# A change to a kernel

A Trainium2 kernel in Tile. Each change is traced through the code before it is run; then its result is given, and at the end why.

## The reference

~~~python
import numpy as np
import jax
import jax.numpy as jnp
def _softmax(x, axis=-1):
    return jax.nn.softmax(x, axis=axis)
def _gelu(x):
    return jax.nn.gelu(x, approximate=True)
def _silu(x):
    return jax.nn.silu(x)
def _sigmoid(x):
    return jax.nn.sigmoid(x)
def _layernorm(x, axis=-1, eps=1e-05):
    m = jnp.mean(x, axis=axis, keepdims=True)
    v = jnp.var(x, axis=axis, keepdims=True)
    return (x - m) / jnp.sqrt(v + eps)
def _scatter_add(tgt, idx, src, axis=0):
    return tgt.at[idx].add(src)
def _segment_sum(src, seg, n):
    return jax.ops.segment_sum(src, seg, n)
kernel_name = 'mk_adaln_ffn_d1_seqx_r2_178a76'
def setup_inputs(seed: int=0):
    np.random.seed(seed)
    _w = jnp.asarray
    def _rec_inputs():
        import jax
        import jax.numpy as jnp
        _rk = jax.random.key(seed)
        x = -0.000125 + 0.9999 * jax.random.normal(jax.random.fold_in(_rk, 1), (2, 2048, 512), jnp.float32)
        _lenS = 2048 - jax.random.randint(jax.random.fold_in(_rk, 7), (2,), 0, max(1, 2048 // 4) + 1, jnp.int32)
        _lenS2 = 2048 - jax.random.randint(jax.random.fold_in(_rk, 8), (2,), 0, max(1, 2048 // 4) + 1, jnp.int32)
        cond_1024 = 0.00513981 + 1.0024 * jax.random.normal(jax.random.fold_in(_rk, 11), (2, 512), jnp.float32)
        return (x, cond_1024)
    x, cond_1024 = _rec_inputs()
    def _L0_cond_setup():
        import jax, jax.numpy as jnp
        import numpy as np
        IN_FEATURES = 512
        OUT_FEATURES = 512
        BATCH = 32
        SEQ = 512
        EPS = 1e-08
        key = jax.random.key(seed)
        k1, k2, k3 = jax.random.split(key, 3)
        Efou = jax.random.normal(k1, (BATCH, SEQ, IN_FEATURES), dtype=jnp.float32)
        y = jax.random.normal(k2, (BATCH, IN_FEATURES), dtype=jnp.float32)
        weight = jax.random.normal(k3, (IN_FEATURES, OUT_FEATURES), dtype=jnp.float32)
        return {'Efou': Efou, 'y': y, 'weight': weight}
    _L0_cond_all = _L0_cond_setup()
    _L0_cond_in = {k: v for k, v in _L0_cond_all.items() if k in ('weight',)}
    del _L0_cond_all
    def _L0_ffn_setup():
        import jax, jax.numpy as jnp
        import numpy as np
        D_MODEL = 512
        HIDDEN = 2048
        N_ROUTING = 2
        key = jax.random.key(seed)
        ks = jax.random.split(key, 10)
        s = 0.02
        x = jax.random.normal(ks[0], (4, 2048, D_MODEL), dtype=jnp.float32)
        gate_w = jax.random.normal(ks[1], (N_ROUTING, D_MODEL), dtype=jnp.float32) * s
        w1 = jax.random.normal(ks[2], (N_ROUTING, D_MODEL, HIDDEN), dtype=jnp.float32) * s
        b1 = jax.random.normal(ks[3], (N_ROUTING, HIDDEN), dtype=jnp.float32) * s
        w2 = jax.random.normal(ks[4], (N_ROUTING, HIDDEN, D_MODEL), dtype=jnp.float32) * s
        b2 = jax.random.normal(ks[5], (N_ROUTING, D_MODEL), dtype=jnp.float32) * s
        sw1 = jax.random.normal(ks[6], (D_MODEL, HIDDEN), dtype=jnp.float32) * s
        sb1 = jax.random.normal(ks[7], (HIDDEN,), dtype=jnp.float32) * s
        sw2 = jax.random.normal(ks[8], (HIDDEN, D_MODEL), dtype=jnp.float32) * s
        sb2 = jax.random.normal(ks[9], (D_MODEL,), dtype=jnp.float32) * s
        return {'x': x, 'gate_w': gate_w, 'w1': w1, 'b1': b1, 'w2': w2, 'b2': b2, 'sw1': sw1, 'sb1': sb1, 'sw2': sw2, 'sb2': sb2}
    _L0_ffn_all = _L0_ffn_setup()
    _L0_ffn_in = {k: v for k, v in _L0_ffn_all.items() if k in ('gate_w', 'w1', 'b1', 'w2', 'b2', 'sw1', 'sb1', 'sw2', 'sb2')}
    del _L0_ffn_all
    return {'x': x, 'cond_1024': cond_1024, 'L0_cond_weight': _L0_cond_in['weight'], 'L0_ffn_gate_w': _L0_ffn_in['gate_w'], 'L0_ffn_w1': _L0_ffn_in['w1'], 'L0_ffn_b1': _L0_ffn_in['b1'], 'L0_ffn_w2': _L0_ffn_in['w2'], 'L0_ffn_b2': _L0_ffn_in['b2'], 'L0_ffn_sw1': _L0_ffn_in['sw1'], 'L0_ffn_sb1': _L0_ffn_in['sb1'], 'L0_ffn_sw2': _L0_ffn_in['sw2'], 'L0_ffn_sb2': _L0_ffn_in['sb2']}
def reference(x, cond_1024, L0_cond_weight, L0_ffn_gate_w, L0_ffn_w1, L0_ffn_b1, L0_ffn_w2, L0_ffn_b2, L0_ffn_sw1, L0_ffn_sb1, L0_ffn_sw2, L0_ffn_sb2):
    import jax
    import jax.numpy as jnp
    def _L0_cond_ref(Efou, y, weight):
        import jax, jax.numpy as jnp
        import numpy as np
        IN_FEATURES = 512
        OUT_FEATURES = 512
        BATCH = 32
        SEQ = 512
        EPS = 1e-08
        scale = 1.0 / np.sqrt(np.float32(weight.shape[0]))
        ys = y * scale
        d = jax.lax.rsqrt(jnp.einsum('bi,io->bo', ys * ys, weight * weight) + EPS)
        out = jnp.einsum('bsi,io->bso', Efou * ys[:, None, :], weight) * d[:, None, :]
        return out
    def _L0_ffn_ref(x, gate_w, w1, b1, w2, b2, sw1, sb1, sw2, sb2):
        import jax, jax.numpy as jnp
        import numpy as np
        D_MODEL = 512
        HIDDEN = 2048
        N_ROUTING = 2
        B, S, D = x.shape
        xf = x.reshape(-1, D)
        gate_scores = xf @ gate_w.T
        gate_probs = jax.nn.softmax(gate_scores, axis=-1)
        top1 = jnp.argmax(gate_probs, axis=-1)
        one_hot = jax.nn.one_hot(top1, N_ROUTING, dtype=xf.dtype)
        masked = xf[None, :, :] * one_hot.T[:, :, None]
        h = jax.nn.relu(jnp.einsum('end,edh->enh', masked, w1) + b1[:, None, :])
        expert_out = jnp.einsum('enh,ehd->end', h, w2) + b2[:, None, :]
        routing_output = expert_out.sum(axis=0)
        shared = jax.nn.relu(xf @ sw1 + sb1) @ sw2 + sb2
        return (routing_output + shared).reshape(B, S, D)
    x = x + _L0_ffn_ref(_L0_cond_ref(x, cond_1024, L0_cond_weight), L0_ffn_gate_w, L0_ffn_w1, L0_ffn_b1, L0_ffn_w2, L0_ffn_b2, L0_ffn_sw1, L0_ffn_sb1, L0_ffn_sw2, L0_ffn_sb2)
    return x
_drawn_inputs = setup_inputs
def setup_inputs(seed=0):
    import zlib
    import numpy as np
    out = dict(_drawn_inputs(seed))
    spreads = {}
    factors = {'L0_ffn_b1': 3.619, 'L0_ffn_sb1': 4.866, 'L0_ffn_sb2': 3.102}
    for name, (base, spread) in spreads.items():
        noise = np.random.default_rng([zlib.crc32(name.encode()), seed]).standard_normal(out[name].shape)
        drawn = base * np.exp(spread * noise) if base else spread * noise
        out[name] = jnp.asarray(drawn.astype(out[name].dtype))
    for name, factor in factors.items():
        out[name] = (out[name] * factor).astype(out[name].dtype)
    return out
~~~

## The kernel

This version passes the check below. Parts that the changes do not touch are left out, as marked.

~~~python
import math
from contextlib import ExitStack
import concourse.bass as bass
import concourse.tile as tile
from concourse import mybir
from concourse.bass import ts
from concourse._compat import with_exitstack
F32 = mybir.dt.float32
I32 = mybir.dt.int32
AF = mybir.ActivationFunctionType
ALU = mybir.AluOpType
@with_exitstack
# ... lines 13 to 27 left out
):
    nc = tc.nc
    P = 128
    D, N = xT.shape
    B = condT.shape[2]
    E = gate.shape[0]
    H = sw1.shape[1]
    assert E == 2
    KD = D // P
    K2 = KD // 2
    T = 512
    NT = N // T
    TPB = NT // B
    NB = N // P
    HC = H // P
    H2 = HC // 2
    GC = 4
    NG = H // (GC * P)
    U = 2 * T
    NU = N // U
    NLARGE = NU - 1
# ... lines 49 to 57 left out
    add, sub = ALU.add, ALU.subtract
    ctx.enter_context(tc.manual_schedule())
    box = {}
    const = ctx.enter_context(tc.tile_pool(name="const", bufs=1))
    wpool = ctx.enter_context(tc.tile_pool(name="wpool", bufs=3))
    work = ctx.enter_context(tc.tile_pool(name="work", bufs=1))
    dram = ctx.enter_context(tc.tile_pool(name="dram", bufs=1, space=bass.MemoryType.DRAM))
    psum = ctx.enter_context(tc.tile_pool(name="psum", bufs=4, space=bass.MemoryType.PSUM))
    def bank(tag, name):
        return psum.tile([P, T], F32, tag=tag, name=name)
    def io(name, shape=None):
        return work.tile(shape or [P, D], F32, tag="io", name=name, bufs=4)
    zs_all = work.tile([P, 7, K2, T], F32, tag="zs", name="zs_all")
    B11, T1, T2, T4, B21, B22, B12 = range(7)
    def zslot(i, W=T):
        return zs_all[:, i].rearrange("p k w -> p (k w)")[:, : K2 * W].rearrange("p (k w) -> p k w", k=K2)
    zD = dram.tile([N + P, D], F32, name="zD")
    zTD = [dram.tile([P, KD, U], F32, name=f"zTD{u}") for u in range(NU)]
# ... lines 76 to 85 stand in the diff
    zeroC = dram.tile([E, P, KD], F32, name="zeroC")
    cond_sb = const.tile([P, KD, B], F32, name="cond_sb")
    nc.sync.dma_start(cond_sb, condT)
    cw_sb = wpool.tile([P, KD, D], F32, tag="w2", name="cw_sb")
    cw_v = cw.rearrange("(k p) o -> p k o", p=P)
    xT_v = xT.rearrange("(k p) n -> p k n", p=P)
    xt = {}
    def load_xT(u):
        xt[u] = work.tile([P, KD, U], F32, tag=f"h{u % 2}", name=f"xt{u}")
        for t in range(2):
            nc.sync.dma_start(xt[u][:, :, ts(t, T)], xT_v[:, :, u * U + t * T : u * U + (t + 1) * T])
# ... lines 97 to 99 left out
    half = K2 * P
# ... lines 101 to 110 left out
    b2_sb = wpool.tile([P, D], F32, tag="w1", name="b2_sb")
    nc.scalar.dma_start(b2_sb[: E + 1, :], b2)
    load_xT(1)
    gate_sb = wpool.tile([P, E, D], F32, tag="w1", name="gate_sb")
    nc.sync.dma_start(gate_sb, gate.unsqueeze(0).to_broadcast([P, E, D]))
    idle = bank("pa", "idle")
    for _ in range(9):
# ... lines 118 to 124 left out
    before = const.tile([P, P], F32, name="before")
# ... lines 126 to 140 left out
    def sums(o, a11, a12, a21, a22):
        s1, s2, s3, s4 = o
        nc.vector.tensor_add(s1, a21, a22)
        nc.vector.tensor_sub(s2, s1, a11)
        nc.vector.tensor_sub(s3, a11, a21)
        nc.vector.tensor_sub(s4, a12, s2)
# ... lines 147 to 152 left out
        for part in parts:
# ... lines 154 to 161 left out
    cwS = {0: wpool.tile([P, 4, K2, K2 * P], F32, tag="w2", name="cwS0")}
    cw2 = wpool.tile([P, KD, D], F32, tag="w2", name="cw2")
    dd = const.tile([P, KD, B], F32, name="dd")
    bsum = const.tile([P, KD], F32, name="bsum")
    def modulation_parts():
# ... lines 167 to 186 left out
        nc.vector.tensor_scalar(nt, nt, -0.5, 1.5, ALU.mult, add)
        nc.vector.tensor_mul(dd, d0, nt)
        yield
        pb = bank("pa", "pb")
        for o in range(KD):
            nc.tensor.matmul(
                pb[:, o : o + 1], b2_sb[: E + 1, ts(o, P)], ones[: E + 1, :1], start=True, stop=True
            )
        nc.vector.tensor_copy(bsum, pb[:, :KD])
# ... lines 196 to 250 stand in the diff
    def zeros_add(e, q, r):
        if q == 0:
            part[e] = work.tile([P, D], F32, tag="zrow", name=f"part{e}", bufs=2)
        for i in range(4):
            s = rb1[:, e, i * H4 + q : i * H4 + q + 1]
            if q == 0 and i == 0:
                nc.vector.tensor_scalar_mul(part[e], r[:, i, :], s)
            else:
                nc.vector.scalar_tensor_tensor(part[e], r[:, i, :], s, part[e], ALU.mult, add)
        if q == H4 - 1:
            zero_late.append(lambda: zeros_end(e))
    def zeros_end(e):
        pc = bank("pa", f"pcr{e}")
        nc.tensor.matmul(pc[:1, :D], ones[:, :1], part[e], start=True, stop=True)
        row = io(f"crow{e}")
        nc.vector.tensor_copy(row[:1, :], pc[:1, :D])
        nc.gpsimd.dma_start(zeroR[1 - e].unsqueeze(0), row[:1, :])
        pc = bank("pa", f"pcc{e}")
        for o in range(KD):
            nc.tensor.matmul(pc[:, o : o + 1], part[e][:, ts(o, P)], ones[:, :1], start=True, stop=True)
# ... lines 271 to 296 stand in the diff
    score = const.tile([P, NB], F32, name="score")
    mask = const.tile([P, NB], F32, name="mask")
    zt = {}
    def rows_of(u, j, tag="pa"):
        pt = bank(tag, f"pt{u}_{j}")
        for k in range(KD):
            nc.tensor.transpose(pt[:, ts(k, P)], zt[u][:, k, ts(j, P)], ident)
        zr = io(f"zr{u}_{j}")
        nc.scalar.copy(zr, pt)
        junk = work.tile([P, D], F32, tag="zp", name=f"junk{u}_{j}")
        c = u * (U // P) + j
        nc.vector.scalar_tensor_tensor(
            junk, zr, 1.0, gdiff, ALU.mult, ALU.mult, accum_out=score[:, c : c + 1],
        )
        nc.gpsimd.dma_start(zD[ts(c, P), :], zr)
    def z_sums(W=T):
        z = [zslot(i, W) for i in range(7)]
        nc.vector.tensor_sub(z[T1], z[B12], z[B11])
# ... lines 315 to 320 stand in the diff
    lo, hi, t0, t1 = slice(0, K2), slice(K2, KD), slice(0, T), slice(T, U)
    def z_unit(u):
        b = u * U // (N // B)
        x_ = xt[u]
        z_ = zt[u] = work.tile([P, KD, U], F32, tag=f"h{2 + u % 2}", name=f"zt{u}")
        rows = list(range(U // P)) if u > 0 else []
        a11, a12, a21, a22 = halves(cws[:, b])
        s1, s2, s3, s4 = (cwS[b][:, i] for i in range(4))
        x11, x12, x21, x22 = x_[:, lo, t0], x_[:, lo, t1], x_[:, hi, t0], x_[:, hi, t1]
        x1, x2, x4 = (
            work.tile([P, K2, T], F32, tag=tag, name=f"x{i}_{u}", bufs=2)
            for i, tag in ((1, "cr"), (2, "cr"), (4, "cs"))
        )
        def product(tag, j, a, x, ps=None):
            start = ps is None
            if rows:
                rows_of(u - 1, rows.pop(0), "po" if j in (6, 7, 4, 3) else "pa")
            if start:
                ps = [bank(tag, f"z{j}_{u}_{i}") for i in range(K2)]
            for k in range(K2):
                for i in range(K2):
                    nc.tensor.matmul(
                        ps[i], a[:, k, ts(i, P)], x[:, k, :],
                        start=(start and k == 0), stop=(k == K2 - 1), skip_group_check=not start,
                    )
            return ps
        def temps(tag):
            return [work.tile([P, T], F32, tag=tag, name=f"z{tag}{u}_{i}", bufs=2) for i in range(K2)]
        def scaled(o, i, k):
            nc.scalar.mul(o, i, dd[:, k, b : b + 1])
        c1, u2, u3 = temps("s1"), temps("u2"), temps("u3")
        p1 = product("po", 1, a11, x11)
# ... lines 353 to 378 left out
        if u == 0:
            p5 = product("po", 5, s1, x1)
            next(modulation)
        p6 = product("pa", 6, s2, x2)
# ... lines 383 to 387 left out
        p7 = product("pa", 7, s3, x12)
# ... lines 389 to 403 left out
            cwS[1] = sums0(1, wpool.tile([P, 4, K2, K2 * P], F32, tag="w2", name="cwS1"))
        p4 = product("pa", 4, a22, x4)
# ... lines 406 to 419 left out
        w = wpool.tile([P, 14, P], F32, tag="w1", name=f"w1m_{c}")
# ... lines 421 to 424 left out
        def make():
            sums([w[:, 6 + 2 * i : 8 + 2 * i] for i in range(4)], w[:, 0:2], w[:, 2:4], a21, w[:, 4:6])
            nc.gpsimd.dma_start(s1S[0, c].rearrange("p s k h -> p (s k) h"), w[:, 6:14])
        return w, make
    first = []
# ... lines 430 to 444 left out
    def small(name, shape=None, dtype=F32):
        return const.tile(shape or [P, 1], dtype, name=name)
    def sort_parts():
# ... lines 448 to 451 left out
        r1 = small("r1", [P, NB])
# ... lines 453 to 499 left out
        def step(acc, r, at, by, name):
            jump = small(name, [P, NB])
            nc.vector.tensor_scalar(jump, r, at, by, ALU.is_ge, ALU.mult)
            nc.vector.tensor_add(acc, acc, jump)
# ... lines 504 to 536 left out
        lo = small("lo", [P, NB])
        nc.vector.tensor_copy(lo, lo_i)
        hi = small("hi", [P, NB])
# ... lines 540 to 571 left out
        yield
    sort = sort_parts()
    late = []
    def begin_late(n):
        for i in range(min(n, len(late))):
            if not isinstance(late[i], list):
                late[i] = [late[i]()]
    def run_late(n, ahead=2):
        begin_late(n)
        for _ in range(min(n, len(late))):
            late.pop(0)[0]()
        begin_late(ahead)
    def unit(name, W, src, bias, row, hooks, after):
# ... lines 585 to 591 stand in the diff
        Q = W // 2
        def quarter(x):
            return x.rearrange("p k w -> p (k w)").rearrange("p (c q) -> p c q", q=Q)
        places = [quarter(zslot(i, W)) for i in range(7)]
        class Operand:
            def __init__(self, x, at):
                left, right = slice(0, Q), slice(Q, W)
                b11, b12, b21, b22 = x[:, :H4, left], x[:, :H4, right], x[:, H4:, left], x[:, H4:, right]
                t1, t2, t4 = (places[i] for i in at[:3])
                t3 = places[at[3]] if len(at) > 3 else b12
                self.of = {"a11": b11, "S1": t1, "S2": t2, "S3": t3, "a22": t4, "a12": b21, "S4": b22}
                self.sums = [
                    lambda: nc.vector.tensor_sub(t1, b12, b11),
                    lambda: nc.vector.tensor_sub(t2, b22, t1),
                    lambda: nc.vector.tensor_sub(t3, b22, b12),
                    lambda: nc.vector.tensor_sub(t4, b21, t2),
# ... lines 608 to 671 stand in the diff
        o11, o12, o21, o22 = o_t[:, lo, t0], o_t[:, lo, t1], o_t[:, hi, t0], o_t[:, hi, t1]
        def at(name):
            for f in hooks.get(name, ()):
                f()
        left, right = slice(0, D // 2), slice(D // 2, D)
        def layer2_once():
            def product(tag, j, wsrc, h, ps=None):
                w = wpool.tile([P, H2, D // 2], F32, tag="w2", name=f"w2{name}_{j}")
                nc.sync.dma_start(w, wsrc)
                start = ps is None
                if start:
                    ps = [half_bank(tag, f"q{j}{name}_{i}") for i in range(K2)]
                for c in range(H2):
                    for i in range(K2):
                        nc.tensor.matmul(
                            ps[i], w[:, c, ts(i, P)], h[:, c, :],
                            start=(start and c == 0), stop=(c == H2 - 1), skip_group_check=not start,
                        )
                return ps
# ... lines 691 to 734 left out
            c1, c2 = (work.tile([P, K2, W], F32, tag="cr", name=f"c{i}{name}", bufs=2) for i in range(2))
# ... lines 736 to 756 left out
                t = wpool.tile([P, 4, H4, P], F32, tag="w2", name=f"w2{name}_{step}_0")
# ... lines 758 to 760 left out
                t = wpool.tile([P, 3 * H4 * P], F32, tag="w2", name=f"w2{name}_{step}_1")
# ... lines 762 to 768 left out
                def product(m, tag=None, ps=None):
                    start = ps is None
                    if start:
                        ps = bank(tag, f"{m}{name}_{step}")[:, :Q]
                    for c in range(H4):
                        nc.tensor.matmul(
                            ps, w[m][:, c, :], x.of[m][:, c, :],
                            start=(start and c == 0), stop=(c == H4 - 1), skip_group_check=not start,
                        )
                    return ps
                def more():
                    nonlocal n
                    n += 1
                    upto = -(-len(fill) * n // 7)
                    for f in fill[len(done) : upto]:
                        f()
                        done.append(f)
                    at(("n", step, n))
                def temp(tag):
                    return work.tile([P, Q], F32, tag=tag, name=f"{tag}{name}_{step}", bufs=2)
# ... lines 789 to 842 left out
        po = [bank("po", f"po{name}_{j}") for j in range(n // P)]
# ... lines 844 to 875 left out
    def hosted(name, zt, load, bias, after):
        W = 2 * P
        po = []
        ws = [load(0, W)]
        def step(c):
# ... lines 881 to 893 left out
            for i in range(2):
                hc = 2 * c + i
# ... lines 896 to 908 left out
        hooks = {("in", c): [lambda c=c: step(c)] for c in range(H2)}
        hooks.update({c: [lambda: box.pop(name)()] for c in range(H2)})
        return hooks
    def shared_after(u):
        def after(j):
# ... lines 914 to 916 left out
            def then(pt):
                nc.vector.tensor_add(xr, pt, xr)
                nc.gpsimd.dma_start(accD[ts(c, P), :], xr)
            return then
        return after
    def stored(a1, d1, name):
        def weights(c):
            w = wpool.tile([P, 14, P], F32, tag="w1", name=f"w1{name}_{c}")
            nc.sync.dma_start(w[:, 0:4, :], a1(c))
            nc.sync.dma_start(w[:, 4:6, :], a1(c + H2)[:, K2:, :])
            nc.sync.dma_start(w[:, 6:14, :], d1(c))
            return w, lambda: None
        return weights
    def shared_weights(u):
        return made if u == 0 else stored(
            shared_a1, lambda c: s1S[0, c].rearrange("p s k h -> p (s k) h"), f"s{u}"
        )
    def shared_src(u, ws):
        return (
            shared_weights(u),
            lambda i: sw2.rearrange("(i c p) d -> i p c d", p=P, i=2)[i],
# ... lines 938 to 943 stand in the diff
    def begin(k):
        ev = nc.values_load(
            box["tab"][:, k : k + 1], engines=(mybir.EngineType.SP,), min_val=0, max_val=E - 1,
            skip_runtime_bounds_check_because="a comparison's result, 0 or 1",
        )
        b1p = work.tile([P, HC], F32, tag="b1p", name=f"b1p{k}", bufs=3)
        nc.sync.dma_start(b1p, b1T[bass.ds(ev, 1), :, :].rearrange("e p c -> p (e c)"))
        if pieces[k][1] >= T:
            zero = work.tile([P, KD], F32, tag="zc", name=f"zc{k}", bufs=2)
            nc.sync.dma_start(zero, zeroC[bass.ds(ev, 1)].rearrange("e p k -> p (e k)"))
        else:
            zero = work.tile([P, D], F32, tag="zrow", name=f"zrow{k}", bufs=2)
# ... lines 956 to 968 left out
    def prepare_unit(k):
        s0, n = pieces[k]
        W = n // 2
        slots = {(0, 0): B11, (1, 0): B21, (1, 1): B22, (0, 1): B12}
        def m0():
            rows = []
            for i in range(2):
                t = work.tile([P, 2, D], F32, tag="cs", name=f"rows{k}_{i}", bufs=2)
                rows += [t[:, 0], t[:, 1]]
            rows += [work.tile([P, D], F32, tag="u3", name=f"row{k}_{i}", bufs=2) for i in range(2)]
            rows += [io(f"zr{k}_{j}") for j in range(2)]
            rows = rows[: n // P]
            for j, r in enumerate(rows):
                gather(r, s0 // P + j)
            box["rows"] = rows
# ... lines 984 to 994 stand in the diff
        def first():
            zt = tile_of()
            rows = [io(f"zr{k}_{j}") for j in range(n // P)]
            for j, r in enumerate(rows):
                gather(r, s0 // P + j)
            box[key] = zt, rows, begin(k)
        def second():
            zt, rows, _ = box[key]
            turn(f"{k}", rows, lambda q: zt[:, q, :n])
        return {at0: [first], at1: [second]}
    def zp_tile():
        return work.tile([P, KD, 2 * P], F32, tag="zp", name="zp")
    def merge(*ds):
        out = {}
        for d in ds:
            for k, v in d.items():
                out.setdefault(k, []).extend(v)
        return out
    def routed_after(k, zero=None):
        def after(j):
            c = pieces[k][0] // P + j
            at = bass.IndirectOffsetOnAxis(ap=box["idx"][:, c : c + 1], axis=0)
            ar = io(f"ar{c}")
            nc.gpsimd.indirect_dma_start(out=ar, out_offset=None, in_=accD[:, :], in_offset=at)
            if zero is not None:
                nc.vector.tensor_add(ar, ar, zero)
            def then(pt):
                nc.vector.tensor_add(ar, pt, ar)
                nc.gpsimd.indirect_dma_start(out=out[:, :], out_offset=at, in_=ar, in_offset=None)
            return then
        return after
    LARGE, HALF, SMALLS = NLARGE, NLARGE + 1, NLARGE + 2
    def sort_step():
# ... lines 1028 to 1056 stand in the diff
                0: [lambda: [rows_of(NU - 1, j) for j in range(4, U // P)]],
            })
        if u < NU - 1:
            hooks = merge(hooks, {
                ("n", 6, 7): [lambda: load_z(u + 1)],
                ("n", 4, 6): [lambda: z_sums()],
            })
        if u + 1 < NU:
            hooks = merge(hooks, first_weights(lambda: shared_weights(u + 1)))
        else:
            hooks = merge(hooks, next_routed(0), next_small(SMALLS))
        unit(f"s{u}", T, shared_src(u, box["ws"]), b1_sb[:, E, :], bsum, hooks, shared_after(u))
    def hosted_small(k):
        zp, _, (ev, b1s, zrow) = box["zp"]
        own = one_of(ev)
        def load(c, W):
            w = wpool.tile([P, KD * W + 2 * D], F32, tag="w2", name=f"ws{k}_{c}")
            nc.sync.dma_start(
                w[:, : KD * W].rearrange("p (k h) -> p k h", k=KD),
                w1[own, :, ts(c, W)].rearrange("e (k p) h -> p (e k) h", p=P),
            )
            nc.sync.dma_start(
                w[:, KD * W :].rearrange("p (c d) -> p c d", c=2),
                w2[own, ts(c, W), :].rearrange("e (c p) d -> p (e c) d", p=P),
            )
            return w
        return hosted(f"r{k}", zp[:, :, :P], load, b1s, routed_after(k, zrow))
    for k in range(NLARGE + 1):
        ev, b1p, zcol = box["b"]
        one = one_of(ev)
        src = (
            routed_weights(k, ev),
            lambda j: w2.rearrange("e (i c p) d -> e i p c d", p=P, i=2)[one, j].rearrange(
                "e p c d -> p (e c) d"
            ),
# ... lines 1092 to 1097 stand in the diff
        else:
            hooks = next_small(HALF, "m1", "m3")
        if k + 1 < NLARGE:
            hooks = merge(hooks, next_small(SMALLS + k + 1))
        unit(f"r{k}", pieces[k][1] // 2, src, b1p, zcol, hooks, routed_after(k))
    s0, n = pieces[HALF]
    zt, _, (ev, b1p, zrow) = box["zp"]
    one = one_of(ev)
    def load(g):
        at = 2 * (g % 3)
        a = zs_all[:, at : at + 2].rearrange("p s k w -> p (s k w)").rearrange("p (k h) -> p k h", k=KD)
        nc.sync.dma_start(a, w1[one, :, ts(g, GC * P)].rearrange("e (k p) h -> p (e k) h", p=P))
        c = wpool.tile([P, GC, D], F32, tag="w2", name=f"w2l_{g}")
        nc.sync.dma_start(c, w2[one, ts(g, GC * P), :].rearrange("e (c p) d -> p (e c) d", p=P))
        return a, c
    piece("l", zt, n, load, b1p, {}, routed_after(HALF, zrow))
    run_late(len(late))
def kernel(x, cond_1024, L0_cond_weight, L0_ffn_gate_w, L0_ffn_w1, L0_ffn_b1,
# ... lines 1116 to 1120 left out
    B, S, D = a["x"].shape
    P = 128
    KD = D // P
    E, H = a["L0_ffn_b1"].shape
# ... lines 1125 to 1143 left out
    for name, v in ins:
        v = np.ascontiguousarray(v)
        arrays[name] = v
        args.append(nc.dram_tensor(name, v.shape, mybir.dt.from_np(v.dtype), kind="ExternalInput").ap())
    args.append(nc.dram_tensor("out", (B * S + P, D), F32, kind="ExternalOutput").ap())
# ... lines 1149 to 1153 left out
~~~

## The check

Each version is built for the chip and then run in the instruction-level simulator with its race detector on. The run must end, and the outputs must be finite and agree with the reference within bounds. A version can fail by a data race, a semaphore race, a deadlock, NaN or inf, wrong values, a read of memory that it has not written, or a refusal by the build. The simulator fills memory that was never written with NaN and refuses most reads of bytes that still belong to an earlier tile. Tile gives a tile its slot at its first write; tiles of one tag take their slots in the order in which the code first writes them, while other ready work may be reordered; a deadlock over slots is found when the kernel is built.

## Change 1, to the kernel above

~~~diff
--- before.py
+++ after.py
@@ -76,10 +76,12 @@
     accD = dram.tile([N + P, D], F32, name="accD")
     s1S = dram.tile([1, H2, P, 4, K2, P], F32, name="s1S")
     s2S = dram.tile([1, 4, P, H2, D // 2], F32, name="s2S")
-    s1E = dram.tile([E, H2, P, 4, K2, P], F32, name="s1E")
     s2E = dram.tile([E, 4, P, H2, D // 2], F32, name="s2E")
     H4 = H2 // 2
     LV = ("A11", "A12", "A22", "S1", "S2", "S3", "S4")
+    s1E = dram.tile([E, H4, P, 4, K2, 2 * P], F32, name="s1E")
+    w1E = dram.tile([E, P, 7, H4 // 2, 2, 7, P], F32, name="w1E")
+    PARTS = ("S2", "S3", "S1", "S4", "a12", "a22", "a11")
     w2S = dram.tile([1, 7, P, 4, H4, P], F32, name="w2S")
     w2E = dram.tile([E, 7, P, 4, H4, P], F32, name="w2E")
     zeroR = dram.tile([E, D], F32, name="zeroR")
@@ -196,55 +198,79 @@
         yield
     modulation = modulation_parts()
     gdiff = work.tile([P, D], F32, tag="zrow", name="gdiff", bufs=2)
-    def job1(e, c):
-        r = work.tile([P, KD, 2, P], F32, tag="cr", name="r1", bufs=2)
-        for i in range(2):
-            nc.gpsimd.dma_start(
-                r[:, :, i, :], w1[e][:, ts(c + i * H2, P)].rearrange("(k p) h -> p k h", p=P)
-            )
-        def make():
-            o = work.tile([P, 4, K2, P], F32, tag="zp", name="o1")
-            lo, hi = slice(0, K2), slice(K2, KD)
-            sums([o[:, i] for i in range(4)], r[:, lo, 0], r[:, hi, 0], r[:, lo, 1], r[:, hi, 1])
-            nc.sync.dma_start(s1E[e, c], o)
-        return make
     def split_twice(todo):
-        def load(src, q, *_):
-            r = wpool.tile([P, 4, D], F32, tag="w2", name="jobr")
-            nc.gpsimd.dma_start(r, src.rearrange("(j k q p) d -> q p (j k) d", p=P, q=H4, k=2)[q])
-            return r
+        steps, held = [], {}
         def group(l0, x, y):
             s2_, s3_, s1_, s4_ = (y[:, l0 : l0 + x(0, 0).shape[1], i] for i in range(4))
             sums((s1_, s2_, s3_, s4_), x(0, 0), x(1, 0), x(0, 1), x(1, 1))
-        def keep(dst, q, l0, n, y):
+        def job(i, load, q, keep_sums, keep, then):
+            def take():
+                if i not in held:
+                    held[i] = wpool.tile([P, 4, D], F32, tag="w2", name="jobr")
+                    load(held[i])
+                return held[i]
+            def first():
+                r = take()
+                S = held["S"] = wpool.tile([P, 4, 2, D // 2], F32, tag="w2", name="jobs")
+                a, b = slice(0, D // 2), slice(D // 2, D)
+                sums([S[:, i] for i in range(4)], r[:, 0:2, a], r[:, 2:4, a], r[:, 0:2, b], r[:, 2:4, b])
+                keep_sums(S)
+            def of_sums(l):
+                S = held["S"]
+                y = work.tile([P, 2, 4, P], F32, tag="cs", name="y", bufs=2)
+                group(0, lambda k, m: S[:, l : l + 2, k, ts(m, P)], y)
+                keep(3 + l, 2, y, lambda k, m: S[:, l : l + 2, k, m * P : D // 2])
+                if l and i + 1 < len(todo):
+                    steps_of[i + 1]()
+            def of_blocks(l0):
+                S, r = held["S"], held[i]
+                y = S.rearrange("p s k d -> p (s k d)")[:, : 12 * P].rearrange("p (l m d) -> p l m d", l=3, m=4)
+                rj = r.rearrange("p (j k) d -> p j k d", k=2)
+                if l0 == 0:
+                    part = lambda k, m, to=D // 2: rj[:, :, k, m * P : to]
+                    n = 2
+                else:
+                    part = lambda k, m, to=D: rj[:, 1:2, k, D // 2 + m * P : to]
+                    n = 1
+                group(l0, lambda k, m: part(k, m, (l0 // 2) * (D // 2) + (m + 1) * P), y)
+                keep(l0, n, y[:, l0 : l0 + n], part)
+            steps_of.append(take)
+            steps.append((4, first))
+            steps.append((2.5, lambda: of_sums(0)))
+            steps.append((2.5, lambda: of_sums(2)))
+            steps.append((2.5, lambda: of_blocks(0)))
+            steps.append((1.5, lambda: of_blocks(2)))
+            if then:
+                steps.append((4, lambda: then(q, held[i])))
+        steps_of = []
+        for i, j in enumerate(todo):
+            job(i, *j)
+        return steps_of[0], steps
+    def job_w1(e, q):
+        def load(r):
+            for c in range(KD):
+                nc.gpsimd.dma_start(
+                    r[:, c].rearrange("p (g h) -> p g h", h=P),
+                    w1[e][ts(c, P), :].rearrange("p (g q h) -> q p g h", g=4, q=H4)[q],
+                )
+        def keep_sums(S):
+            nc.sync.dma_start(s1E[e, q], S)
+        def keep(l0, n, y, x):
+            to = w1E[e, :, l0 : l0 + n, q // 2, q % 2]
+            nc.sync.dma_start(to[:, :, 0:4], y)
+            nc.sync.dma_start(to[:, :, 4:6], x(1, 0).rearrange("p l (m h) -> p l m h", h=P))
+            nc.sync.dma_start(to[:, :, 6], x(0, 0)[:, :, :P])
+        return load, q, keep_sums, keep, None
+    def job_w2(src, q, dst, store, then):
+        def load(r):
+            nc.gpsimd.dma_start(r, src.rearrange("(j k q p) d -> q p (j k) d", p=P, q=H4, k=2)[q])
+        def keep_sums(S):
+            for k in range(2):
+                nc.sync.dma_start(store.rearrange("s p (k q) d -> q k p s d", q=H4)[q, k], S[:, :, k])
+        def keep(l0, n, y, x):
             for i in range(4):
                 nc.sync.dma_start(dst[l0 : l0 + n].rearrange("l p m q d -> q m p l d")[q, i], y[:, :, i])
-        held = load(*todo[0])
-        yield
-        a, b = slice(0, D // 2), slice(D // 2, D)
-        for i, (src, q, dst, store, then) in enumerate(todo):
-            r = held
-            S = wpool.tile([P, 4, 2, D // 2], F32, tag="w2", name="jobs")
-            sums([S[:, i] for i in range(4)], r[:, 0:2, a], r[:, 2:4, a], r[:, 0:2, b], r[:, 2:4, b])
-            for k in range(2):
-                nc.sync.dma_start(store.rearrange("s p (k q) d -> q k p s d", q=H4)[q, k], S[:, :, k])
-            yield
-            for l in (0, 2):
-                y = work.tile([P, 2, 4, P], F32, tag="cs", name="y", bufs=2)
-                group(0, lambda k, m: S[:, l : l + 2, k, ts(m, P)], y)
-                keep(dst, q, 3 + l, 2, y)
-            if i + 1 < len(todo):
-                held = load(*todo[i + 1])
-            yield
-            y = S.rearrange("p s k d -> p (s k d)")[:, : 12 * P].rearrange("p (l m d) -> p l m d", l=3, m=4)
-            rj = r.rearrange("p (j k) d -> p j k d", k=2)
-            group(0, lambda k, m: rj[:, :, k, ts(m, P)], y)
-            group(2, lambda k, m: rj[:, 1:2, k, D // 2 + m * P : D // 2 + (m + 1) * P], y)
-            keep(dst, q, 0, 3, y)
-            if then:
-                yield
-                then(q, r)
-            yield
+        return load, q, keep_sums, keep, then
     part = {}
     rb1 = const.tile([P, E, HC], F32, name="rb1")
     zero_late = []
@@ -271,26 +297,29 @@
         col = const.tile([P, KD], F32, name=f"ccol{e}")
         nc.vector.tensor_copy(col, pc[:, :KD])
         nc.gpsimd.dma_start(zeroC[1 - e], col)
-    class Jobs:
-        def __init__(self, jobs):
-            self.jobs, self.make = jobs, None
-        def step(self, more=True):
-            make, self.make = self.make, (self.jobs.pop(0)() if self.jobs and more else None)
-            if make:
-                make()
-    expert_jobs = Jobs([lambda e=e, c=c: job1(e, c) for e in range(E) for c in range(H2)])
-    split_jobs = [(sw2, q, w2S[0], s2S[0], None) for q in range(H4)]
+    split_jobs = [job_w2(sw2, q, w2S[0], s2S[0], None) for q in range(H4)]
+    split_jobs += [job_w1(e, q) for e in range(E) for q in range(H4)]
     for e in range(E):
         split_jobs += [
-            (w2[e], q, w2E[e], s2E[e], lambda q, r, e=e: zeros_add(e, q, r)) for q in range(H4)
+            job_w2(w2[e], q, w2E[e], s2E[e], lambda q, r, e=e: zeros_add(e, q, r)) for q in range(H4)
         ]
     def split_hooks(n):
-        steps = split_twice([split_jobs.pop(0) for _ in range(n)])
+        begin_first, steps = split_twice([split_jobs.pop(0) for _ in range(n)])
+        total = sum(c for c, _ in steps)
+        slots = 2 * (H2 - 1) - 1
+        state = [0, 0.0]
         def step():
             for f in zero_late[:]:
                 zero_late.remove(f)
                 f()
-            next(steps, None)
+            if state[0] == 0:
+                begin_first()
+            upto = total * state[0] / slots
+            state[0] += 1
+            while steps and state[1] + steps[0][0] / 2 <= upto:
+                cost, f = steps.pop(0)
+                state[1] += cost
+                f()
         hooks = {c: [step] for c in range(H2 - 1)}
         hooks.update({("in", c): [step] for c in range(H2 - 1)})
         return hooks
@@ -315,6 +344,13 @@
         nc.vector.tensor_sub(z[T2], z[B22], z[T1])
         nc.vector.tensor_sub(z[B12], z[B22], z[B12])
         nc.vector.tensor_sub(z[T4], z[B21], z[T2])
+    def quarter_sums(t, x):
+        Q = x.shape[2] // 2
+        b11, b12, b21, b22 = x[:, 0, :Q], x[:, 0, Q:], x[:, 1, :Q], x[:, 1, Q:]
+        nc.vector.tensor_sub(t[:, 0], b12, b11)
+        nc.vector.tensor_sub(t[:, 1], b22, t[:, 0])
+        nc.vector.tensor_sub(t[:, 2], b22, b12)
+        nc.vector.tensor_sub(t[:, 3], b21, t[:, 1])
     def load_z(u):
         for slot, k, t in ((B11, 0, 0), (B21, K2, 0), (B22, K2, T), (B12, 0, T)):
             nc.gpsimd.dma_start(zslot(slot), zTD[u][:, k : k + K2, t : t + T])
@@ -585,7 +621,7 @@
         V = 2 * W
         def half_bank(tag, name):
             return bank(tag, name)[:, :W]
-        weights, a2, d2, ws, split = src
+        weights, a2, d2, first_ws, split, split1 = src
         h11, h22, h21, h12 = (
             work.tile([P, H2, W], F32, tag=f"h{i}", name=f"h{i}{name}") for i in range(4)
         )
@@ -608,64 +644,177 @@
                 ]
         if split is not None:
             x1 = Operand(h11, (0, 1, 2, 3))
-        last = None
-        ws = list(ws) + [weights(c) for c in range(len(ws), 2)]
-        for c in range(H2):
-            if c == 0:
-                ws[0][1]()
-            if c + 1 < H2:
-                ws[c + 1][1]()
-            if len(ws) < min(c + 3, H2):
-                ws.append(weights(c + 2))
-            w = ws[c][0]
-            def product(ps, wi, zi, start, stop, w=w):
-                for k in range(K2):
-                    nc.tensor.matmul(
-                        ps, w[:, wi + k, :], zslot(zi, W)[:, k, :],
-                        start=(start and k == 0), stop=(stop and k == K2 - 1),
-                        skip_group_check=not start,
-                    )
-            def temp(tag):
-                return work.tile([P, W], F32, tag=tag, name=f"{tag}{name}_{c}", bufs=2)
-            def relu(o, i, half, c=c):
-                hc = c + half * H2
-                nc.scalar.activation(o, i, AF.Relu, bias=bias[:, hc : hc + 1], scale=1.0)
-            s1, u2, u3 = temp("s1"), temp("u2"), temp("u3")
-            p1 = half_bank("pa", f"p1{name}_{c}")
-            product(p1, 0, B11, True, True)
-            nc.scalar.copy(s1, p1)
-            if last is not None:
-                last()
-            p6 = half_bank("pa", f"p6{name}_{c}")
-            product(p6, 8, T2, True, True)
-            nc.vector.tensor_add(u2, p6, s1)
-            product(p1, 2, B21, False, True)
-            relu(h11[:, c, :], p1, 0)
-            for f in hooks.get(("in", c), ()):
-                f()
-            p7 = half_bank("pa", f"p7{name}_{c}")
-            product(p7, 10, B12, True, True)
-            nc.vector.tensor_add(u3, p7, u2)
-            p5 = half_bank("po", f"p5{name}_{c}")
-            product(p5, 6, T1, True, True)
-            nc.vector.tensor_add(h22[:, c, :], p5, u3)
-            relu(h22[:, c, :], h22[:, c, :], 1)
-            p4 = half_bank("pa", f"p4{name}_{c}")
-            product(p4, 4, T4, True, True)
-            nc.vector.tensor_add(h21[:, c, :], p4, u3)
-            relu(h21[:, c, :], h21[:, c, :], 1)
-            def last(c=c, p5=p5, u2=u2, product=product, relu=relu):
-                product(p5, 12, B22, False, True)
-                nc.vector.tensor_add(h12[:, c, :], p5, u2)
-                relu(h12[:, c, :], h12[:, c, :], 0)
-            if c > 0:
-                run_late(V // U + 1)
-            for f in hooks.get(c, ()):
-                f()
-        if split is not None:
-            for f in x1.sums:
-                f()
-        last()
+        def layer1_once():
+            last = None
+            ws = list(first_ws) + [weights(c) for c in range(len(first_ws), 2)]
+            for c in range(H2):
+                if c == 0:
+                    ws[0][1]()
+                if c + 1 < H2:
+                    ws[c + 1][1]()
+                if len(ws) < min(c + 3, H2):
+                    ws.append(weights(c + 2))
+                w = ws[c][0]
+                def product(ps, wi, zi, start, stop, w=w):
+                    for k in range(K2):
+                        nc.tensor.matmul(
+                            ps, w[:, wi + k, :], zslot(zi, W)[:, k, :],
+                            start=(start and k == 0), stop=(stop and k == K2 - 1),
+                            skip_group_check=not start,
+                        )
+                def temp(tag):
+                    return work.tile([P, W], F32, tag=tag, name=f"{tag}{name}_{c}", bufs=2)
+                def relu(o, i, half, c=c):
+                    hc = c + half * H2
+                    nc.scalar.activation(o, i, AF.Relu, bias=bias[:, hc : hc + 1], scale=1.0)
+                s1, u2, u3 = temp("s1"), temp("u2"), temp("u3")
+                p1 = half_bank("pa", f"p1{name}_{c}")
+                product(p1, 0, B11, True, True)
+                nc.scalar.copy(s1, p1)
+                if last is not None:
+                    last()
+                p6 = half_bank("pa", f"p6{name}_{c}")
+                product(p6, 8, T2, True, True)
+                nc.vector.tensor_add(u2, p6, s1)
+                product(p1, 2, B21, False, True)
+                relu(h11[:, c, :], p1, 0)
+                for f in hooks.get(("in", c), ()):
+                    f()
+                p7 = half_bank("pa", f"p7{name}_{c}")
+                product(p7, 10, B12, True, True)
+                nc.vector.tensor_add(u3, p7, u2)
+                p5 = half_bank("po", f"p5{name}_{c}")
+                product(p5, 6, T1, True, True)
+                nc.vector.tensor_add(h22[:, c, :], p5, u3)
+                relu(h22[:, c, :], h22[:, c, :], 1)
+                p4 = half_bank("pa", f"p4{name}_{c}")
+                product(p4, 4, T4, True, True)
+                nc.vector.tensor_add(h21[:, c, :], p4, u3)
+                relu(h21[:, c, :], h21[:, c, :], 1)
+                def last(c=c, p5=p5, u2=u2, product=product, relu=relu):
+                    product(p5, 12, B22, False, True)
+                    nc.vector.tensor_add(h12[:, c, :], p5, u2)
+                    relu(h12[:, c, :], h12[:, c, :], 0)
+                if c > 0:
+                    run_late(V // U + 1)
+                for f in hooks.get(c, ()):
+                    f()
+            if split is not None:
+                for f in x1.sums:
+                    f()
+            last()
+        def layer1_twice():
+            plan = [
+                ("A11", B11, h11), ("S2", T2, h12), ("S3", B12, h21), ("S1", T1, h22),
+                ("A12", B21, None), ("A22", T4, None), ("S4", B22, None),
+            ]
+            steps = [(j, g) for j in range(7) for g in range(2)]
+            def load(n):
+                j, g = steps[n]
+                return weights(LV.index(plan[j][0]), g)
+            ws = list(first_ws) + [load(n) for n in range(len(first_ws), 2)]
+            def operand(j, t=None):
+                x = zslot(plan[j][1], W)
+                b11, b12, b21, b22 = x[:, 0, :Q], x[:, 0, Q:], x[:, 1, :Q], x[:, 1, Q:]
+                if t is None:
+                    t = work.tile([P, 4, Q], F32, tag="cr", name=f"t{name}_{j}", bufs=2)
+                    quarter_sums(t, x)
+                t1, t2, t3, t4 = (t[:, i] for i in range(4))
+                return {"a11": b11, "S1": t1, "S2": t2, "S3": t3, "a22": t4, "a12": b21, "S4": b22}
+            def places_of(h, g):
+                return [h[:, m * H4 + 2 * g : m * H4 + 2 * g + 2, :] for m in range(2)]
+            def add(o, x):
+                for a, b in zip(o, x):
+                    nc.vector.tensor_add(a, a, b)
+            def relu(h, half, g):
+                for m in range(2):
+                    for i in range(2):
+                        c = m * H4 + 2 * g + i
+                        hc = c + half * H2
+                        nc.scalar.activation(
+                            h[:, c, :], h[:, c, :], AF.Relu, bias=bias[:, hc : hc + 1], scale=1.0
+                        )
+            beside = [f for c in range(H2) for k in (("in", c), c) for f in [hooks.get(k, ())]]
+            calls = 0
+            def more():
+                nonlocal calls
+                calls += 1
+                upto = len(beside) * calls // (2 * len(steps) - 1)
+                while done[0] < upto:
+                    for f in beside[done[0]]:
+                        f()
+                    done[0] += 1
+            done = [0]
+            of = operand(0, box.pop("t"))
+            for n, (j, g) in enumerate(steps):
+                if len(ws) < min(n + 3, len(steps)):
+                    ws.append(load(n + 2))
+                w = ws[n].rearrange("p (c m) h -> p c m h", c=2)
+                if plan[j][2] is not None:
+                    out = places_of(plan[j][2], g)
+                else:
+                    out = [work.tile([P, 2, W], F32, tag="cs", name=f"c{name}_{n}_{m}", bufs=2) for m in range(2)]
+                o11, o12, o21, o22 = (o[:, :, i * Q : (i + 1) * Q] for o in out for i in range(2))
+                def halves_of(t):
+                    return t.rearrange("p (c q) -> p c q", c=2)
+                def product(m, tag=None, ps=None):
+                    start = ps is None
+                    if start:
+                        ps = bank(tag, f"{m}{name}_{n}")
+                    for i in range(2):
+                        nc.tensor.matmul(
+                            halves_of(ps)[:, i], w[:, i, PARTS.index(m)], of[m],
+                            start=(start and i == 0), stop=True, skip_group_check=True,
+                        )
+                    return ps
+                def temp(tag):
+                    return work.tile([P, W], F32, tag=tag, name=f"{tag}{name}_{n}", bufs=2)
+                s1, u2, u3 = temp("s1"), temp("u2"), temp("u3")
+                p1 = product("a11", "po")
+                nc.scalar.copy(s1, p1)
+                p5 = product("S1", "po")
+                p6 = product("S2", "pa")
+                nc.vector.tensor_add(u2, p6, s1)
+                p7 = product("S3", "pa")
+                nc.vector.tensor_add(u3, p7, u2)
+                nc.vector.tensor_add(o22, halves_of(p5), halves_of(u3))
+                product("a12", ps=p1)
+                nc.scalar.copy(o11, halves_of(p1))
+                more()
+                p4 = product("a22", "pa")
+                nc.vector.tensor_add(o21, halves_of(p4), halves_of(u3))
+                product("S4", ps=p5)
+                nc.vector.tensor_add(o12, halves_of(p5), halves_of(u2))
+                if n > 0:
+                    run_late(1)
+                b11, b12, b21, b22 = (places_of(h, g) for h in (h11, h12, h21, h22))
+                if g == 1 and j < 6:
+                    of = operand(j + 1)
+                if j == 1:
+                    add(b12, b11)
+                elif j == 2:
+                    add(b21, b12)
+                elif j == 3:
+                    add(b12, b22)
+                    add(b22, b21)
+                    relu(h22, 1, g)
+                elif j == 4:
+                    add(b11, out)
+                    relu(h11, 0, g)
+                elif j == 5:
+                    add(b21, out)
+                    relu(h21, 1, g)
+                elif j == 6:
+                    if g == 0:
+                        for f in x1.sums:
+                            f()
+                    add(b12, out)
+                    relu(h12, 0, g)
+                more()
+        if split1:
+            layer1_twice()
+        else:
+            layer1_once()
         run_late(len(late))
         o_t = work.tile([P, KD, V], F32, tag="O", name=f"o{name}")
         lo, hi, t0, t1 = slice(0, K2), slice(K2, KD), slice(0, W), slice(W, V)
@@ -938,6 +1087,7 @@
             lambda s: s2S[0, s],
             ws,
             lambda l: w2S[0, l],
+            False,
         )
     pieces = [(k * U, U) for k in range(NLARGE)] + [(MID, T), (MID2, 2 * P)]
     pieces += [(SMALL + j * P, P) for j in range(NSMALL)]
@@ -984,11 +1134,15 @@
         def half(t):
             rows = box["rows"][t * (W // P) : (t + 1) * (W // P)]
             turn(f"{k}_{t}", rows, lambda q: zslot(slots[q // K2, t], W)[:, q % K2, :])
+        def first_sums():
+            if n == U:
+                box["t"] = work.tile([P, 4, W // 2], F32, tag="cs", name=f"t{k}", bufs=2)
+                quarter_sums(box["t"], zslot(B11, W))
         return {
             "m0": [m0, lambda: box.update(b=begin(k))],
             ("n", 4, 1): [lambda: half(0)],
             ("n", 4, 3): [lambda: half(1)],
-            ("n", 4, 6): [lambda: z_sums(W)],
+            ("n", 4, 6): [first_sums, lambda: z_sums(W)],
         }
     def prepare_rows(k, key, tile_of, at0, at1):
         s0, n = pieces[k]
@@ -1028,29 +1182,36 @@
         next(sort, None)
     def routed_weights(k, ev):
         one = one_of(ev)
+        if k < NLARGE:
+            def weights(l, g):
+                w = wpool.tile([P, 14, P], F32, tag="w1", name=f"w1r{k}_{l}_{g}")
+                nc.sync.dma_start(w, w1E[one, :, l, g].rearrange("e p c m h -> p (e c m) h"))
+                return w
+            return weights
         return stored(
             lambda c: w1[one, :, ts(c, P)].rearrange("e (k p) h -> p (e k) h", p=P),
-            lambda c: s1E[one, c].rearrange("e p s k h -> p (e s k) h"),
+            lambda c: s1E[one, c % H4, :, :, :, ts(c // H4, P)].rearrange("e p s k h -> p (e s k) h"),
             f"r{k}",
         )
     def one_of(ev):
         return bass.ds(ev, 1)
-    def first_weights(get):
+    def first_weights(get, which=((0,), (1,), (2,))):
         def do():
             weights = get()
-            box["ws"] = [weights(c) for c in range(3)]
+            box["ws"] = [weights(*c) for c in which]
         return {"m2": [do]}
     def next_routed(k):
-        return merge(prepare_unit(k), first_weights(lambda: routed_weights(k, box["b"][0])))
+        which = [(LV.index(l), g) for l, g in (("A11", 0), ("A11", 1), ("S2", 0))]
+        return merge(prepare_unit(k), first_weights(
+            lambda: routed_weights(k, box["b"][0]), *([which] if k < NLARGE else [])
+        ))
     def next_small(k, at0=("n", 3, 1), at1=("n", 4, 5)):
         return prepare_rows(k, "zp", zp_tile, at0, at1)
     box["ws"] = [(w, lambda: None) for w, _ in first]
     for u in range(NU):
-        hooks = split_hooks((4, 3, 3, 2)[u])
+        hooks = split_hooks((4, 5, 5, 6)[u])
         if u < 2:
             hooks = merge(hooks, {c: [sort_step] for c in [*range(1, H2 - 1), "m2", "m3", "m4"]})
-        if u > 0:
-            hooks = merge(hooks, {c: [lambda c=c: expert_jobs.step(c < H2 - 2)] for c in range(H2 - 1)})
         if u == 0:
             hooks = merge(hooks, {
                 ("in", 0): [lambda: [rows_of(NU - 1, j) for j in range(4)]],
@@ -1092,6 +1253,7 @@
             lambda s: s2E[one, s].rearrange("e p c d -> p (e c) d"),
             box["ws"],
             (lambda l: w2E[one, l].rearrange("e p m q d -> p (e m) q d")) if k < NLARGE else None,
+            k < NLARGE,
         )
         if k < NLARGE:
             hooks = merge(hosted_small(SMALLS + k), next_routed(k + 1))
~~~

### Trace

1. Hunks in order.
 - DRAM: `s1E` becomes `[E, H4, P, 4, K2, 2 * P]`; `w1E` and `PARTS` are new.
 - `split_twice` becomes a list of costed steps. `job_w1` and `job_w2` use tags `w2` and `cs`; `job1` with its `cr`/`zp` tiles goes.
 - `Jobs` is removed. `split_hooks` paces the steps by cost over hook calls.
 - `quarter_sums` is new.
 - `unit` takes `split1`; `layer1_once` is the old body, `layer1_twice` is new (tags `cr`, `cs`, `s1`, `u2`, `u3`; banks `pa`, `po`).
 - `prepare_unit` adds `first_sums`, which puts `box["t"]` in `cs`.
 - `routed_weights`, `first_weights` and `next_routed` use (level, group) indices.
 - Job counts go from (4,3,3,2) to (4,5,5,6), and the `expert_jobs` hooks go.

2. Sizes: H=2048, HC=16, H2=8, H4=4, D=512, KD=4, K2=2, T=512, U=1024, NU=4, NLARGE=3.

3. `job_w1` load: `"p (g q h) -> q p g h"` with g=4, q=4, h=128 puts hidden column g·512+q·128+h at `r[:, c, g*128+h]`. Columns 0:256 are the first outer hidden half. `sums` receives (lo,a), (hi,a), (lo,b), (hi,b), the order that the removed `job1` used. `S[p,s,k,m*128+h]` goes whole into `s1E[e, q]`, with shapes [128,4,2,256] on both sides. The small reader takes `c % H4` and `ts(c // H4, P)`: c=5 gives q=1, m=1, which is hidden 512+128. This matches.

4. `w1E` parts: `group` fills y in the order S2, S3, S1, S4; `to[:, :, 4:6]` is x(1,0) as (a12, a22); `to[:, :, 6]` is a11. `PARTS` lists exactly that. Levels: blocks 0 and 1 are A11 and A12 (j=0 and j=1 on columns 0:256), 2 is A22 (j=1, columns 256:512), and 3+l are S1..S4. `LV` agrees. For l0=2, `to` is 256+(m+1)·128, which is correct.

5. Does y over `S` destroy live data? y takes the first 1536 floats of S in `of_blocks`, after both `of_sums` and their stores in program order. Tile orders a write after earlier reads, so the alias is safe.

6. Slots of `w2` (3): r, S and the next r, taken in `of_sums(2)`. The next S is first written in the next `first`, after the old S and r have had their last reads. No cycle arises here.

7. `layer1_twice` algebra: h11=A11·B11, h12=S2·T2, h21=S3·T3, h22=S1·T1. `add(b12, b11)` gives u2 and `add(b21, b12)` gives u3. At j=3, h12 becomes u2+p5 and h22 becomes u3+p5. Then j=4 adds A12·B21 to h11, j=5 adds A22·T4 to h21, and j=6 adds S4·B22 to h12. Each relu follows the final add, with `half` 0,1,1,0 as in the old body.

8. PSUM bits: `start=(start and i == 0)` clears the whole bank on the first matmul, the Trainium skill's zero region on trn2. The i=1 matmul then finds its columns' bits clear and overwrites. Reopening p1 with a12 adds on set bits. Contraction is one 128-row chunk, so one matmul per output half is enough.

9. `x1.sums` at n=12 writes slots B11, T1, T2, T4. Their readers (j=0,3,1,5) are issued by n=11, and `operand(6)` reads B22. h11 was finished at j=4. This is ordered.

10. `box["t"]` holds a `cs` slot from ("n",4,6) to step n=1 of the next unit. Whether layer 2 steps 5 and 6 need two `cs` slots lies in lines left out; that stays open.

11. `split_hooks` pacing: `slots = 2 * (H2 - 1) - 1` = 13, and the hooks are `("in", c)` and `c` for c=0..6, so 14 calls with state 0..13. Call 0 has upto=0 and runs only `begin_first`. At state 13, upto equals total, so every remaining step passes `state[1] + cost/2 <= upto`. Do all jobs run? 4+5+5+6=20, and the list holds 4+8+8=20. Yes, and `sw2` is complete in u=0.

12. Which jobs fall in u=3? Indices 14..19: w2 of expert 0 with q=2,3 and of expert 1 with q=0..3. All carry `then`, so each costs 4+2.5+2.5+2.5+1.5+4=17 and the total is 102. At state 12, upto = 102·12/13 = 94.15. The last job's first block step starts at 94 and needs 95.25, so it waits; the remaining block step and the `then` step follow it. All three run at state 13, the 14th and last call, at c=6.

13. What does that last `then` do? `zeros_add(1, 3, r)` reaches `if q == H4 - 1: zero_late.append(lambda: zeros_end(e))`. The only printed drain is `for f in zero_late[:]` at the top of `step`, before the steps run. Does a fifteenth call exist? The hooks cover `range(H2 - 1)`, so c=7 and `("in", 7)` have none, and no later unit calls `split_hooks`. In the old code u=3 had two jobs of four generator steps after the first load, about nine advances in 14 calls, so spare calls drained the list. Now no spare call exists.

14. For expert 0, q=3 is the second job in u=3, so its `zeros_end(0)` is drained and writes `zeroR[1]` and `zeroC[1]`. `zeros_end(1)` alone writes `zeroR[0]` and `zeroC[0]`; no other printed line does.

15. Readers: `begin(k)` loads `zeroC[bass.ds(ev, 1)]` for pieces of at least T rows, and the other branch prepares a `zrow`. With two experts sharing 4096 tokens, pieces of expert 0 exist, and for them ev=0 fetches bytes never written. `unit` receives `zcol` for its output. No printed line fills the row another way; a drain of `zero_late` in an omitted line cannot be excluded, but none of the printed uses points to one.

16. Remaining places: `beside` has 16 entries over 27 counted calls, so all run in order. `run_late(1)` runs 13 times, and `run_late(len(late))` finishes the rest. `which` gives three w1 tiles for bufs=3, and `load(3)` is issued at n=1, after step 0's reads.

17. Forecast: the index maps and the algebra hold. The certain fault on the printed lines is the undrained `zeros_end(1)`: expert 0's zero-contribution vector in `zeroC[0]`/`zeroR[0]` is read without ever having been written. The first event should be that read of unwritten DRAM, with NaN following from it. The `cs` slot question ranks second, as only possible.

Verdict before the run: it reads memory that it has not written, or goes out of bounds (chance of passing: 17 in 100).

### Result

The version produced NaN or inf.

~~~text
NonfiniteError: zeroC_86 has 512 nan elements, 100%
~~~

## Trying a fix

Steps 13 to 15 found it. The 512 nan elements, 100% of what was read, are the P·KD = 128·4 values that one `zeroC[bass.ds(ev, 1)]` load in `begin` fetches. The missing drain of `zeros_end(1)` leaves them unwritten, and `zeroR[0]` likewise.

~~~diff
--- before.py
+++ after.py
@@ -321,4 +321,8 @@
                 state[1] += cost
                 f()
+            if not steps:
+                for f in zero_late[:]:
+                    zero_late.remove(f)
+                    f()
         hooks = {c: [step] for c in range(H2 - 1)}
         hooks.update({("in", c): [step] for c in range(H2 - 1)})
~~~

With the list of steps empty, the fourteenth call of the last unit runs `zeros_end(1)` after `zeros_add(1, 3, r)` and before the hook `m0` reads `zeroC`. It takes two `pa` banks and one `io` tile, as the call for expert 0 does, after `p4` was read. A slot cycle there is unlikely. The larger risk is a race or wrong value in `layer1_twice`, which the stopped run may not have reached; the traced algebra speaks against it. Chance of passing: 85 in 100.

The patched version passed the check.

The run confirms the forecast: with the drain after the last step the check passes, and neither a slot cycle nor a wrong value in `layer1_twice` shows; the patched version was not run on a chip. The patch cures the fault and adds no needless order; the whole repacing stays. Making `slots` one smaller, so that a call is left for the drain, is another place to mend.

## Why change 1 failed

The rule that decides the case comes from the code: a call put off into `zero_late` needs a drain after the append and before its reader. Before the change the two jobs of u=3 needed nine generator advances in 14 calls, so later calls drained the list. The NaN fill is the check's stated rule.

On a chip (not run) the code would add whatever bytes that DRAM held to expert 0's rows, so it is harmed too.

The trace in hindsight. The forecast was right about the fault and the read; the check reported it as NaN, not as the read of unwritten memory that the verdict named. Steps 12 to 15 decided it and hold: the count of 14 calls, the costs and the nine old advances were recounted. Step 15 rested on left-out lines, both for another drain and for expert 0 owning a large enough piece; the NaN in `zeroC`, gone in the patched version, settles both. Step 16 miscounts the calls of `more`: 27 is the divisor, and 14 steps make 28 calls; all 16 entries have run by the 27th, so its conclusion stands. Step 10's `cs` doubt also rested on left-out lines. The patched version keeps those `cs` lines unchanged, so they do not fail this check.

To carry over. When work is repaced over a fixed number of hook calls and its last step queues a deferred call drained only at the start of a later hook, count the calls and check that one remains after the last step and before the reader, or drain the list once more after that step.
